# A change to a kernel

A Trainium2 kernel in raw Bass. Each change is traced through the code before it is run; then its result is given, and at the end why.

## The inputs

The reference program's inputs, by name, type and shape:

~~~text
x: float32 [64, 64, 512]
itok_B_0_6: int32 [64]
L0_cond_W: float32 [512, 512]
L0_cond_A: float32 [8, 16, 512]
L0_cond_Bm: float32 [8, 512, 16]
L0_cond_scalings: float32 [8]
L0_ffn_Wsh_up: float32 [2, 512, 256]
L0_ffn_Wsh_down: float32 [2, 256, 512]
L0_ffn_Wrt_up: float32 [16, 512, 256]
L0_ffn_Wrt_down: float32 [16, 256, 512]
L0_ffn_W_router: float32 [512, 16]
~~~

## The kernel

This version passes the check below. Parts that the changes do not touch are left out, as marked.

~~~python
from contextlib import ExitStack
import concourse.bass as bass
from concourse import mybir
F32 = mybir.dt.float32
BF16 = mybir.dt.bfloat16
F16 = mybir.dt.float16
I32 = mybir.dt.int32
U32 = mybir.dt.uint32
ALU = mybir.AluOpType
ACT = mybir.ActivationFunctionType
AX_X = mybir.AxisListType.X
RMAX = bass.bass_isa.ReduceOp.max
P = 128
B, S, H = 64, 64, 512
TOK = B * S
HK = H // P
D = 256
DM = D // P
E_SH, E_RT = 2, 16
K_TOP = 2
N_AD, RANK = 8, 16
AR = N_AD * RANK
assert AR == P
CHUNK = 256
NT = CHUNK // P
NB = CHUNK // S
NC = TOK // CHUNK
TT = TOK // P
EM = E_SH * DM
EARLY = 6
LATE = NC - EARLY
AHEAD = range(EARLY + 2, EARLY + 6)
NJ = (TOK * K_TOP + E_RT * (P - 1)) // P
# ... lines 34 to 40 stand in the diff
WE = 2 * (WU + WD)
SPLITS = 2 * (E_RT + 1)
A_HALF = NC // 2
SCALED = LIN_W, LIN_A, SH_UP, SH_DN, RT_UP, RT_DN, C_EARLY, C_ALL = range(8)
SH_FIRST, SH_REST, ROUTED = range(3)
# ... lines 46 to 48 left out
HEAD = 2 * (TOP + 1) + H.bit_length() - 1 - (TOP + 1)
assert EARLY == NC - EARLY - 4 and EARLY <= A_HALF and NC % 4 == 0 and NC == E_RT and EM == HK and NG == 8
def adaln_moe_kernel(nc, xT, x_rows, idx, WT, AT, BmT, scal, sh_up, sh_dn, rt_w, w_r, out):
    ctx = ExitStack()
    with ctx:
        def sb(name, shape, dt=F32):
            return ctx.enter_context(nc.sbuf_tensor(name, shape, dt))
        def sem(name):
            return ctx.enter_context(nc.semaphore(name))
        def sems(name, n=2):
            return [sem(f"{name}{s}") for s in range(n)]
        xc_dram = nc.dram_tensor("xc_dram", [TOK, H], F32, kind="Internal").ap()
        xcT_dram = nc.dram_tensor("xcT_dram", [NC, P, HK * CHUNK], F32, kind="Internal").ap()
        s_dram = nc.dram_tensor("s_dram", [TOK, H], F32, kind="Internal").ap()
        r_dram = nc.dram_tensor("r_dram", [NJ * P, H], F32, kind="Internal").ap()
        shw = sb("shw", [P, E_SH, WE], F16)
        rtw = sb("rtw", [P, E_RT + 1, WE], F16)
        def arrived(e):
            return rtw[:, bass.ds(e, 1), :].rearrange("p a n -> p (a n)").bitcast(F32)
        w_place, a_place = 13, 14
        w_in = arrived(w_place).rearrange("p (k h) -> p k h", k=HK)
        at_in = arrived(a_place)[:, 0:HK * AR].rearrange("p (k r) -> p k r", k=HK)
        spare = rtw[:, E_RT, :].bitcast(F32)
        condT_in = spare[:, 0:HK * CHUNK]
        xres = spare[:, HK * CHUNK:].rearrange("p (t h) -> p t h", t=NT)
# ... lines 74 to 80 stand in the diff
        tmp = sb("tmp", [P, EM * CHUNK])
        mid = [tmp[:, s * D:(s + 1) * D] for s in range(2)]
        xp = [v[:].bitcast(F16).rearrange("p (a k t) -> p a k t", a=2, k=HK) for v in (tmp, arena)]
        midT = [tmp[:, (2 + s) * D:(3 + s) * D].bitcast(F16).rearrange("p (a m t) -> p a m t", a=2, m=DM) for s in range(2)]
        region = sb("region", [P, HK * H + HK * AR + H + HK * E_RT])
        def carve(sizes):
            at, views = 0, []
            for shape, dt in sizes:
                n = 1
                for d in shape:
                    n *= d
                words = n * (4 if dt is F32 else 2) // 4
                v = region[:, at:at + words]
                at += words
                if dt is not F32:
                    v = v.bitcast(dt)
                if len(shape) == 2:
                    v = v.rearrange("p (a b) -> p a b", a=shape[0])
                if len(shape) == 3:
                    v = v.rearrange("p (a b c) -> p a b c", a=shape[0], b=shape[1])
                views.append(v)
            assert at <= HK * H + HK * AR + H + HK * E_RT
            return views
        wt, at_, bmt, wr = carve([((2, HK, H), F16), ((2, HK, AR), F16), ((H,), F32), ((HK, E_RT), F32)])
        acc0, acc1, pref = carve([((TT, E_RT), F32)] * 3)
# ... lines 106 to 113 stand in the diff
            return late[:, bass.ds(c * NT * H, n * NT * H)].rearrange("p (t h) -> p t h", h=H)
        def routed_row(slot, r, t):
            at = ((NC + slot * K_TOP + r) * NT + t) * H
            return late[:, at:at + H]
        ident = sb("ident", [P, P])
        lower = sb("lower", [P, P], BF16)
        ones = sb("ones", [P, P], BF16)
        iota_p = xam[1][:].bitcast(F16).rearrange("p (l n) -> p l n", n=GRP // 2)
        iota_e = sb("iota_e", [P, E_RT])
        tok_no = sb("tok_no", [P, TT], F16)
        part_i = sb("part_i", [P, 1], I32)
        part_f = sb("part_f", [P, 1])
        ad_i = sb("ad_i", [P, 1], I32)
# ... lines 127 to 129 left out
        idx_b = sb("idx_b", [P, B], I32)
# ... lines 131 to 134 left out
        best_i_c = [sb(f"best_i_c{s}", [P, NT, 8], U32) for s in range(2)]
# ... lines 136 to 143 left out
        hi_i, lo_i = [arena[:, at + n * K_TOP * TT:at + (n + 1) * K_TOP * TT].bitcast(I32)
                      .rearrange("p (r t) -> p r t", r=K_TOP) for n in range(2)]
        at += 2 * K_TOP * TT
        hi_f, lo_f = [arena[:, at + n * K_TOP * TT // 2:at + (n + 1) * K_TOP * TT // 2].bitcast(F16)
                      .rearrange("p (r t) -> p r t", r=K_TOP) for n in range(2)]
        cnt_i = sb("cnt_i", [P, E_RT], I32)
        tiles_i = sb("tiles_i", [P, E_RT], I32)
# ... lines 151 to 154 left out
        pos = sb("pos", [P, K_TOP, TT], I32)
        past = sb("past", [P, E_RT])
        tile_col = sb("tile_col", [P, 1])
        tile_e = sb("tile_e", [1, NJ_ALL // 2, 4], I32)
        tok = sb("tok", [P, NJ_ALL], I32)
# ... lines 160 to 163 left out
        expo = sb("expo", [P, len(SCALED)], I32)
        neg_expo = sb("neg_expo", [P, len(SCALED)], I32)
        scale = sb("scale", [P, len(SCALED)], I32)
        unscale = sb("unscale", [P, len(SCALED)], I32)
# ... lines 168 to 170 left out
        x_expo = [sb(f"x_expo{s}", [P, 1], I32) for s in range(2)]
        x_unscale = [sb(f"x_unscale{s}", [P, 1], I32) for s in range(2)]
        x_scale = [sb(f"x_scale{s}", [P, 1], I32) for s in range(2)]
        un_cond = [sb(f"un_cond{s}", [P, 1]) for s in range(2)]
# ... lines 175 to 186 stand in the diff
            sem("lot_max_ready"), sem("lot_sum_ready"), sem("largest_ready"), sem("reduced"), sem("scale_ready"), sem("un_ready"))
        w_half, w_split, c_chunk_ready = sem("w_half"), sem("w_split"), sem("c_chunk_ready")
# ... lines 189 to 195 stand in the diff
        lin_half, lin_split = sem("lin_half"), sem("lin_split")
        x_max_found, x_max_ready, x_reduced = sem("x_max_found"), sem("x_max_ready"), sem("x_reduced")
        x_expo_ready, x_scale_ready = sem("x_expo_ready"), sem("x_scale_ready")
        x_half, x_split = sem("x_half"), sem("x_split")
        act_loaded, act_used = sems("act_loaded"), sem("act_used")
        xa_ready, xam_ready = sem("xa_ready"), sem("xam_ready")
        cond_ready, rows_ready = sem("cond_ready"), sem("rows_ready")
        xpose_ready, condT_ready = sem("xpose_ready"), sem("condT_ready")
        rows_stored, condT_stored = sems("rows_stored"), sems("condT_stored")
        logit_ready, logit_copied, best_ready = sem("logit_ready"), sem("logit_copied"), sem("best_ready")
        place_found, top_ready = sem("place_found"), sem("top_ready")
        onehot_ready, prefix_ready = sem("onehot_ready"), sem("prefix_ready")
        shifted_ready, exp_ready = sem("shifted_ready"), sem("exp_ready")
        tile_col_ready, tile_row_ready = sem("tile_col_ready"), sem("tile_row_ready")
        place_ready, place_used, sorted_ready = sem("place_ready"), sem("place_used"), sem("sorted_ready")
        up_ready, gelu_ready = sem("up_ready"), sem("gelu_ready")
# ... lines 212 to 219 stand in the diff
        rrow_stored = sems("rrow_stored")
        y_loaded, e_loaded, c_r_loaded = sems("y_loaded"), sems("e_loaded"), sems("c_r_loaded", 4)
        half_weighed, weighed, e_half_weighed, e_weighed = (
            sem("half_weighed"), sem("weighed"), sem("e_half_weighed"), sem("e_weighed"))
        out_stored, e_stored = sem("out_stored"), sem("e_stored")
        block = ctx.enter_context(nc.Block())
        def flat(ap):
            return ap.rearrange("p k t -> p (k t)")
        def chunk_rows(dram, c):
            return dram[bass.ds(c * CHUNK, CHUNK), :].rearrange("(t p) h -> p t h", p=P)
        def chunk_T(dram, c):
# ... lines 231 to 236 stand in the diff
            return region[:, HK * H:HK * H + HK * CHUNK] if c % 2 == 0 and c < EARLY else condT_in
        def late_condT(s, c=None):
            if c in AHEAD:
                return (arena[:], xres.rearrange("p t h -> p (t h)"),
                        *[v[:].rearrange("p t h -> p (t h)") for v in rows])[c - AHEAD[0]]
            at = (NC + 4 * K_TOP + s) * NT * H
            return late[:, at:at + HK * CHUNK]
        def late_tmp(s):
            at = (NC + 4 * K_TOP + 2) * NT * H
            return late[:, at:at + EM * CHUNK] if s else tmp[:]
# ... lines 247 to 253 left out
        def _(sp):
# ... lines 255 to 273 left out
            def store_cond(c, s):
                sp.wait_ge(rows_ready, NT * c + NT)
                sp.dma_start(chunk_rows(xc_dram, c), rows[s][:]).then_inc(rows_stored[s], 16)
                sp.wait_ge(condT_ready, NT * c + NT)
                sp.dma_start(chunk_T(xcT_dram, c), flat(hid[s][:])).then_inc(condT_stored[s], 16)
# ... lines 279 to 296 left out
            with sp.Fori(E_RT // 4 - 1, A_HALF - 2) as i:
# ... lines 298 to 319 left out
            def store_early_sums(c):
                sp.wait_ge(shared_ready, NT * c + NT)
                sp.dma_start(chunk_rows(s_dram, c), rows[c % 2][:]).then_inc(rows_stored[c % 2], 16)
                if c + 1 < EARLY:
                    load_x(c + 1)
            sp.wait_ge(cond_ready, TT)
            for c in range(2, 5):
                next_condT(c)
            store_early_sums(0)
            next_condT(5)
# ... lines 330 to 337 stand in the diff
            for c in AHEAD:
                if c >= AHEAD[2]:
                    sp.wait_ge(rows_stored[c % 2], 16 * (A_HALF + EARLY // 2))
                sp.dma_start(late_condT(c % 2, c), chunk_T(xcT_dram, c)).then_inc(ahead_loaded, 16)
# ... lines 342 to 351 stand in the diff
                sp.wait_ge(actT_ready, 2 * i + s + 1)
                if 2 * i + s + 2 not in AHEAD:
                    load_condT(2 * i + s + 2, s, late_condT(s))
                sp.wait_ge(y_loaded[s], 16 * (i - EARLY // 2 + 1))
# ... lines 356 to 362 left out
            sp.wait_ge(r_dn_ready, NJ)
# ... lines 364 to 376 left out
            def store_early(k, n):
                sp.wait_ge(e_weighed, k + n)
                sp.dma_start(out[k * CHUNK:(k + n) * CHUNK, :].rearrange("(t p) h -> p t h", p=P),
# ... lines 380 to 397 left out
        def _(pool):
# ... lines 399 to 403 left out
            nc.gpsimd.memset(ident[:], 0.0).then_inc(masks, 1)
# ... lines 405 to 407 left out
            nc.gpsimd.affine_select(out=ident[:], in_=ident[:], compare_op=ALU.not_equal, fill=1.0, base=0,
# ... lines 409 to 420 left out
            for c in range(2, NC):
                x_reduce(c, c % 2)
                if c == NC // 2 + 1:
                    reduce_max(3, RT_UP, C_ALL)
            reduce_max(4, C_ALL, C_ALL + 1)
            pool.wait_ge(onehot_ready, 1)
            nc.gpsimd.iota(iota_j, [[1, NJ_ALL], [0, GRP]], base=0, channel_multiplier=0,
                           allow_small_or_imprecise_dtypes=True).then_inc(sort_iotas, 1)
            nc.gpsimd.iota(iota_p, [[1, P], [0, GRP // 2]], base=0, channel_multiplier=0,
                           allow_small_or_imprecise_dtypes=True).then_inc(sort_iotas, 1)
# ... lines 431 to 454 stand in the diff
                for r in range(K_TOP):
                    for t in range(NT):
                        n = c * NT + t
                        nc.gpsimd.indirect_dma_start(
                            out=routed_row(slot, r, t), out_offset=None, in_=r_dram,
                            in_offset=bass.IndirectOffsetOnAxis(ap=pos[:, r, n:n + 1].bitcast(U32), axis=0),
                        ).then_inc(c_r_loaded[slot], 16)
            pool.wait_ge(r_dn_ready, NJ)
            for s in range(2):
                pool.wait_ge(rrow_stored[s], 16 * (NJ_2 + 1 - s))
# ... lines 465 to 476 left out
        def _(act):
            def high(dst, src, n):
                nc.scalar.activation(dst, src, ACT.Copy, scale=col(scale, n).bitcast(F32)).then_inc(w_half, 1)
            def high_shared(u):
                part, place, n = shared_w(u)
                nc.scalar.activation(part(0), place, ACT.Copy, scale=col(scale, n).bitcast(F32)).then_inc(w_half, 1)
            def high_routed(e):
                act.wait_ge(w_split, 2 * e + 1)
                high(rtw[:, bass.ds(e, 1), UP_HI:UP_HI + WU].rearrange("p a n -> p (a n)"), arrived(e + 1)[:, 0:WU], RT_UP)
                act.wait_ge(w_split, 2 * e + 2)
                high(rtw[:, bass.ds(e, 1), DN_HI:DN_HI + WD].rearrange("p a n -> p (a n)"), arrived(e + 1)[:, WU:], RT_DN)
            def high_condT(c, s, n=C_ALL, early=False, place=None):
# ... lines 489 to 496 left out
                src, by = place or (early_condT(c) if early else late_condT(s, c)), col(scale, n).bitcast(F32)
                nc.scalar.activation(actT[s][:, 0], by_block(src), ACT.Copy, scale=by).then_inc(condT_half, 1)
            def lot_sums(e):
# ... lines 500 to 504 left out
                for u in range(2):
                    place = rtw[:, 0, u * WU:(u + 1) * WU] if e > 5 else shw[:, u, DN_LO:DN_LO + WD]
                    last = nc.scalar.activation(place, arrived(e + 1)[:, u * WU:(u + 1) * WU], ACT.Abs,
                                                accum_out=lot_max[:, u, e:e + 1])
                last.then_inc(lot_sum_ready, 1)
            def high_linear(dst, src, n):
                nc.scalar.activation(dst, src, ACT.Copy, scale=col(scale, n).bitcast(F32)).then_inc(lin_half, 1)
            def high_x(c, s):
                act.wait_ge(x_scale_ready, c - 1)
                act.wait_ge(act_used, c - 1)
                nc.scalar.activation(xp[s][:, 0], act_in[s][:], ACT.Copy, scale=x_scale[s][:].bitcast(F32)).then_inc(x_half, 1)
# ... lines 516 to 583 left out
            with act.Fori(A_HALF // 2 + 1, A_HALF - 1) as i:
# ... lines 585 to 588 left out
            def gelus(c, s, n=SH_REST, early=False, blocks=range(EM)):
# ... lines 590 to 594 left out
                for em in blocks:
                    act.wait_ge(up_ready, EM * c + em + 1)
                    nc.scalar.activation(place[:, em * CHUNK:(em + 1) * CHUNK], UP[em % 2][:, 0:CHUNK], ACT.Gelu,
                                         scale=col(un_up, n)).then_inc(gelu_ready, 1)
            def high_hid(c, s, n=SH_REST, early=False):
# ... lines 600 to 602 left out
                else:
                    act.wait_ge(down_ready, NT * c - NT)
                act.wait_ge(gelu_ready, EM * c + EM)
                nc.scalar.activation(hidT[s][:, 0], by_block(place), ACT.Copy, scale=col(to_mid, n)).then_inc(hid_half, 1)
# ... lines 607 to 623 left out
                high_hid(c, c % 2, SH_FIRST, early=True)
                if c + 2 < EARLY:
                    high_condT(c + 2, c % 2, C_EARLY, early=True)
            act.wait_ge(un_ready, 3)
# ... lines 628 to 657 stand in the diff
            r_rows(NJ - 1, NJ_2, 0)
            def late_step(c, s):
                gelus(c + 1, 1 - s)
# ... lines 661 to 666 stand in the diff
            for c in range(EARLY + 2, NC - 2):
                late_step(c, c % 2)
            gelus(NC - 1, 1)
            high_hid(NC - 1, 1)
        @block.vector
        def _(dve):
# ... lines 673 to 682 left out
            link(nc.vector.tensor_scalar(mask[:], idx_b[:], ad_f[:], sc_col[:], ALU.is_equal, ALU.mult))
            def mask_xa(c, s):
                dve.wait_ge(xa_ready, c + 1)
                nc.vector.tensor_tensor(
                    xam[s][:].rearrange("p (b t) -> p b t", b=NB), XA[:, 0:CHUNK].rearrange("p (b t) -> p b t", b=NB),
                    mask[:, bass.ds(c * NB, NB)].unsqueeze(2).to_broadcast([P, NB, S]), ALU.mult,
                ).then_inc(xam_ready, 1)
            def top(c, s):
# ... lines 691 to 693 left out
                nc.vector.tensor_copy(lg[:, bass.ds(c * NT, NT), :], lg_c[s][:])
# ... lines 695 to 697 left out
                nc.vector.tensor_copy(best[:, bass.ds(c * NT, NT), :], best_c[s][:, :, 0:K_TOP])
# ... lines 699 to 701 left out
                nc.vector.tensor_copy(chosen[:, :, bass.ds(c * NT, NT)],
                                      best_i_c[s][:, :, 0:K_TOP].rearrange("p t r -> p r t")).then_inc(top_ready, 1)
            def row_max(c, s):
                dve.wait_ge(rows_ready, NT * c + NT)
                nc.vector.tensor_reduce(c_chunk[:, bass.ds(c, 1)], rows[s][:].rearrange("p t h -> p (t h)"), AX_X, ALU.max,
                                        apply_absolute_value=True).then_inc(c_chunk_ready, 1)
            def lot_maxima(at):
                e = 4 * at[0] + at[1]
                dve.wait_ge(w_loaded[e], 16)
                nc.vector.tensor_reduce(lot_max[:, :, bass.ds(e, 1)].rearrange("p u a -> p (u a)"),
# ... lines 712 to 720 left out
            def result_scales(n, c, up, dn):
# ... lines 722 to 724 left out
                nc.vector.scalar_tensor_tensor(col(un_dn, n), col(un_up, n), float(1 << HEAD), col(unscale, dn).bitcast(F32),
                                               ALU.mult, ALU.mult).then_inc(un_ready, 1)
            def low(dst, src, n, hi, half):
                dve.wait_ge(w_half, half)
                nc.vector.scalar_tensor_tensor(dst, src, col(scale, n).bitcast(F32), hi, ALU.mult, ALU.subtract).then_inc(w_split, 1)
# ... lines 730 to 740 left out
            def x_scales(c, s):
# ... lines 742 to 746 left out
                nc.vector.tensor_scalar(x_scale[s][:], x_expo[s][:], -1.0, float((TOP + 2 * BIAS) * EXP_ONE),
                                        ALU.mult, ALU.add).then_inc(x_scale_ready, 1)
            def x_low(c, s):
                dve.wait_ge(x_half, c - 1)
                nc.vector.tensor_tensor(un_cond[s][:], x_unscale[s][:].bitcast(F32), col(unscale, LIN_W).bitcast(F32), ALU.mult)
                nc.vector.scalar_tensor_tensor(xp[s][:, 1], act_in[s][:], x_scale[s][:].bitcast(F32), xp[s][:, 0],
                                               ALU.mult, ALU.subtract).then_inc(x_split, 1)
# ... lines 754 to 773 left out
            def low_linear(dst, src, n, hi, half):
                dve.wait_ge(lin_half, half)
                nc.vector.scalar_tensor_tensor(dst, src, col(scale, n).bitcast(F32), hi, ALU.mult, ALU.subtract).then_inc(lin_split, 1)
# ... lines 777 to 808 left out
            nc.vector.tensor_reduce(col(largest, C_EARLY), c_chunk[:, 0:EARLY], AX_X, ALU.max).then_inc(largest_ready, 1)
            scales(3, RT_UP, C_ALL)
            result_scales(SH_FIRST, C_EARLY, SH_UP, SH_DN)
            def low_condT(c, s, place=None, n=C_ALL):
                dve.wait_ge(condT_half, c + 1)
                nc.vector.scalar_tensor_tensor(actT[s][:, 1], by_block(place or late_condT(s, c)), col(scale, n).bitcast(F32),
                                               actT[s][:, 0], ALU.mult, ALU.subtract).then_inc(actT_ready, 1)
            def low_early(c):
                low_condT(c, c % 2, early_condT(c), C_EARLY if c < EARLY else C_ALL)
            def low_early_hid(c):
                dve.wait_ge(hid_half, c + 1)
                nc.vector.scalar_tensor_tensor(hidT[c % 2][:, 1], by_block(tmp[:]), col(to_mid, SH_FIRST),
                                               hidT[c % 2][:, 0], ALU.mult, ALU.subtract).then_inc(hid_ready, 1)
            def add_x(c, tiles=range(NT)):
# ... lines 823 to 825 left out
                for t in tiles:
                    dve.wait_ge(down_ready, NT * c + t + 1)
                    nc.vector.scalar_tensor_tensor(rows[s][:, t, :], DOWN[t][:], col(un_dn, SH_FIRST), xres[:, t, :],
                                                   ALU.mult, ALU.add).then_inc(shared_ready, 1)
# ... lines 830 to 849 left out
            nc.vector.tensor_reduce(col(largest, C_ALL), c_chunk[:], AX_X, ALU.max).then_inc(largest_ready, 1)
# ... lines 851 to 861 left out
            while d < TT:
                nc.vector.tensor_copy(dst[:, 0:d, :], src[:, 0:d, :])
                link(nc.vector.tensor_tensor(dst[:, d:, :], src[:, d:, :], src[:, :TT - d, :], ALU.add))
                if d == 2:
                    link(nc.vector.tensor_tensor(lg[:], lg[:], best[:, :, 0:1].to_broadcast([P, TT, E_RT]), ALU.subtract))
                    nc.vector.tensor_tensor(best[:, :, 1:2], best[:, :, 1:2], best[:, :, 0:1], ALU.subtract).then_inc(shifted_ready, 1)
# ... lines 868 to 900 left out
            def places(g):
# ... lines 902 to 913 left out
                nc.vector.tensor_tensor(in_val[s], in_val[s], tok_no[:, at].unsqueeze(1).to_broadcast([P, NJ_ALL, GRP]),
                                        ALU.mult).then_inc(place_ready, 1)
# ... lines 916 to 929 left out
            scales(4, C_ALL, C_ALL + 1)
            result_scales(SH_REST, C_ALL, SH_UP, SH_DN)
            result_scales(ROUTED, C_ALL, RT_UP, RT_DN)
# ... lines 933 to 935 left out
            nc.vector.tensor_scalar(tok[:], INV[:, 0:NJ_ALL], float(TOK // 2), None, ALU.add).then_inc(sorted_ready, 1)
            add_x(3, range(1))
            low_early(5)
            low_early_hid(4)
# ... lines 940 to 949 stand in the diff
                nc.vector.tensor_scalar(midT[s][:, 0], src, col(to_mid, ROUTED), None, ALU.mult).then_inc(midT_half, 1)
# ... lines 951 to 969 stand in the diff
            link(nc.vector.reciprocal(gate[:, 0, :], zsum[:]))
            link(nc.vector.tensor_tensor(gate[:, 1, :], gate[:, 0, :], best[:, :, 1], ALU.mult))
            def low_hid(c, s):
                dve.wait_ge(hid_half, c + 1)
                nc.vector.scalar_tensor_tensor(hidT[s][:, 1], by_block(late_tmp(s)), col(to_mid, SH_REST),
                                               hidT[s][:, 0], ALU.mult, ALU.subtract).then_inc(hid_ready, 1)
            def add_routed(c, r, slot, signal):
                for t in range(NT):
                    y = sum_rows(c)[:, t, :]
                    last = nc.vector.scalar_tensor_tensor(y, routed_row(slot, r, t), gate[:, r, bass.ds(c * NT + t, 1)], y,
                                                          ALU.mult, ALU.add)
                last.then_inc(signal, 1)
            def weigh(c, slot, m, n, half, done):
# ... lines 983 to 985 left out
                add_routed(c, 1, slot, done)
            def weigh_late(i, s, last=False):
                m = i - EARLY // 2 + 1
                dve.wait_ge(y_loaded[s], 16 * m)
                slot, nth = (2 + s, EARLY // 2 + 1) if last else (s, m)
                weigh(2 * i + s, slot, nth, 2 * i + s - EARLY + 1, half_weighed, weighed)
            def add_shared(c, first=False):
# ... lines 993 to 996 left out
                for t in range(NT):
                    dve.wait_ge(down_ready, NT * c + t + 1)
                    y = sum_rows(c)[:, t, :]
                    nc.vector.scalar_tensor_tensor(y, DOWN[t][:], col(un_dn, SH_REST), y, ALU.mult, ALU.add).then_inc(shared_ready, 1)
# ... lines 1001 to 1025 left out
        def _(pe):
            mm = nc.tensor.matmul
            PASSES = ((0, 0), (0, 1), (1, 0))
            def adapter_inputs(c, i, s, first=False, whole=False):
# ... lines 1030 to 1035 left out
                for k in range(HK):
                    for n, (ap, bp) in enumerate(PASSES[0:1] if whole else PASSES):
                        last = mm(XA[:, 0:CHUNK], at_in[:, k, :] if whole else at_[:, ap, k, :],
                                  act_in[s][:, k, :] if whole else xp[s][:, bp, k, :],
                                  start=(k == 0 and n == 0), stop=(k == HK - 1 and (whole or n == 2)))
                last.then_inc(xa_ready, 1)
            def cond_products(c, s, t, whole=False):
# ... lines 1043 to 1045 left out
                for k in range(HK):
                    for n, (ap, bp) in enumerate(PASSES[0:1] if whole else PASSES):
                        last = mm(COND[NT * s + t][:], act_in[s][:, k, at] if whole else xp[s][:, ap, k, at],
                                  w_in[:, k, :] if whole else wt[:, bp, k, :], start=(k == 0 and n == 0), stop=False)
                if t == NT - 1:
                    last.then_inc(act_used, 1)
            def adapter_products(c, s):
                pe.wait_ge(xam_ready, c + 1)
                for t in range(NT):
                    mm(COND[NT * s + t][:], xam[s][:, t * P:(t + 1) * P], bmt, start=False, stop=True).then_inc(cond_ready, 1)
            def cond_transposes(c, s, first=False):
                for t in range(NT):
# ... lines 1058 to 1060 left out
                    for k in range(HK):
                        last = nc.tensor.transpose(XPOSE[t][:, k * P:(k + 1) * P], rows[s][:, t, k * P:(k + 1) * P], ident[:])
                    last.then_inc(xpose_ready, 1)
            def router_products(c, s, first=False):
# ... lines 1065 to 1067 left out
                for t in range(NT):
                    for k in range(HK):
                        last = mm(LOGIT[:, t * E_RT:(t + 1) * E_RT], hid[s][:, k, t * P:(t + 1) * P], wr[:, k, :],
                                  start=(k == 0), stop=(k == HK - 1))
                last.then_inc(logit_ready, 1)
# ... lines 1073 to 1091 left out
            def prefix_products():
                pe.wait_ge(onehot_ready, 1)
                mm(PRE[:], lower[:], oh_sum[:].rearrange("p t e -> p (t e)"), start=True, stop=True)
                mm(TOT[:], ones[:], oh_sum[:].rearrange("p t e -> p (t e)"), start=True, stop=True).then_inc(prefix_ready, 1)
            def tile_expert_product():
                pe.wait_ge(tile_col_ready, 1)
                mm(TILE_E[0:1, 0:NJ_ALL + 2], tile_col[:], ident[:, 0:NJ_ALL + 2], start=True, stop=True).then_inc(tile_row_ready, 1)
            def inversion_products(g):
                pe.wait_ge(place_ready, g + 1)
                for n in range(GRP):
                    last = mm(INV[:, 0:NJ_ALL], in_part[g % 2][:, :, n], in_val[g % 2][:, :, n],
                              start=(g == 0 and n == 0), stop=(g == NG - 1 and n == GRP - 1))
                last.then_inc(place_used, 1)
            def shared_up(i, s, first=False, blocks=range(EM)):
                c = 2 * i + s
                pe.wait_ge(actT_ready, c + 1)
                for em in blocks:
# ... lines 1109 to 1111 left out
                    for k in range(HK):
                        for n, (wp, xp) in enumerate(PASSES):
                            w0 = (UP_HI, UP_LO)[wp] + k * D + m * P
                            last = mm(UP[em % 2][:, 0:CHUNK], shw[:, e, w0:w0 + P], actT[s][:, xp, k, :],
                                      start=(k == 0 and n == 0), stop=(k == HK - 1 and n == 2))
                    last.then_inc(up_ready, 1)
            def shared_down(i, s, first=False, tiles=range(NT)):
                c = 2 * i + s
                pe.wait_ge(hid_ready, c + 1)
                for t in tiles:
                    if not first:
                        pe.wait_ge(shared_ready, NT * c - NT + t + 1)
                    for em in range(EM):
                        for n, (xp, wp) in enumerate(PASSES):
                            w0 = (DN_HI, DN_LO)[wp] + em % DM * H
                            last = mm(DOWN[t][:], hidT[s][:, xp, em, t * P:(t + 1) * P], shw[:, em // DM, w0:w0 + H],
                                      start=(em == 0 and n == 0), stop=(em == EM - 1 and n == 2))
                    last.then_inc(down_ready, 1)
# ... lines 1130 to 1139 left out
            shared_down(0, 0, first=True, tiles=range(1))
            shared_up(0, 1, blocks=range(3, EM))
            shared_down(0, 0, first=True, tiles=range(1, NT))
            for t in range(NT):
                shared_up(1, 0, blocks=range(2 * t, 2 * t + 2))
                shared_down(0, 1, tiles=range(t, t + 1))
# ... lines 1146 to 1150 left out
            for t in range(NT):
                shared_down(1, 0, tiles=range(t, t + 1))
                inversion_products(2 + t)
            for t in range(NT):
                shared_up(2, 0, blocks=range(2 * t, 2 * t + 2))
                inversion_products(4 + 2 * t)
                inversion_products(5 + 2 * t)
# ... lines 1158 to 1182 stand in the diff
                pe.wait_ge(r_gelu_ready, j + 1)
                if not first:
                    pe.wait_ge(midT_ready, j - 1)
                for m in range(DM):
                    last = nc.tensor.transpose(R_MT[s][:, m * P:(m + 1) * P], mid[s][:, m * P:(m + 1) * P], ident[:])
                last.then_inc(midT_psum, 1)
            def r_down(j, s, e, first=False):
                pe.wait_ge(midT_ready, j + 1)
                if not first:
                    pe.wait_ge(rrow_ready, j - 1)
                for m in range(DM):
                    for n, (xp, wp) in enumerate(PASSES):
                        w0 = (DN_HI, DN_LO)[wp] + m * H
                        last = mm(R_DN[s][:], midT[s][:, xp, m, :], rtw[:, bass.ds(e, 1), w0:w0 + H].rearrange("p a h -> p (a h)"),
                                  start=(m == 0 and n == 0), stop=(m == DM - 1 and n == 2))
                last.then_inc(r_dn_ready, 1)
# ... lines 1199 to 1238 stand in the diff
            r_down(NJ - 1, 0, e[2])
            shared_up(EARLY // 2, 0, blocks=range(1, EM))
            pe.wait_ge(rrow_ready, NJ)
            with pe.Fori(EARLY // 2, A_HALF - 1) as i:
                shared_up(i, 1)
                shared_down(i, 0)
                shared_up(i + 1, 0)
                shared_down(i, 1)
            shared_up(A_HALF - 1, 1)
            shared_down(A_HALF - 1, 0)
            shared_down(A_HALF - 1, 1)
def kernel(x, itok_B_0_6, L0_cond_W, L0_cond_A, L0_cond_Bm, L0_cond_scalings, L0_ffn_Wsh_up, L0_ffn_Wsh_down,
# ... lines 1251 to 1257 left out
    a = np.asarray(L0_cond_A).reshape(AR, H)
    arrays = {
        "xT": np.ascontiguousarray(x.reshape(NC, CHUNK, HK, P).transpose(0, 3, 2, 1)).reshape(NC, P, HK * CHUNK),
        "x_rows": np.ascontiguousarray(x.reshape(TOK, H)),
        "idx": np.asarray(itok_B_0_6),
        "WT": blocks(np.asarray(L0_cond_W).T, 1, HK, H)[:, 0],
        "AT": blocks(a.T, 1, HK, AR)[:, 0],
        "BmT": np.ascontiguousarray(np.asarray(L0_cond_Bm).transpose(0, 2, 1)).reshape(AR, H),
        "scal": np.repeat(np.asarray(L0_cond_scalings), RANK).reshape(AR, 1),
        "sh_up": blocks(L0_ffn_Wsh_up, E_SH, HK, D).reshape(P, E_SH * WU),
        "sh_dn": blocks(L0_ffn_Wsh_down, E_SH, DM, H).reshape(P, E_SH * WD),
        "rt_w": np.concatenate([blocks(L0_ffn_Wrt_up, E_RT, HK, D).reshape(P, E_RT, WU),
                                blocks(L0_ffn_Wrt_down, E_RT, DM, H).reshape(P, E_RT, WD)], axis=2),
# ... lines 1271 to 1276 left out
    out = nc.dram_tensor("out", [TOK, H], F32, kind="ExternalOutput").ap()
    adaln_moe_kernel(nc, *args, out)
    r = run_bass_kernel_spmd(nc, [arrays], core_ids=[0])
    return r.results[0]["out"].reshape(B, S, H)
~~~

## The check

Each version is built for the chip and then run in the instruction-level simulator with its race detector on. The run must end, and the outputs must be finite and agree with the reference within bounds. A version can fail by a data race, a semaphore race, a deadlock, NaN or inf, wrong values, a read of memory that it has not written, or a refusal by the build. The simulator fills memory that was never written with NaN and refuses most reads of bytes that still belong to an earlier tile.

## Change 1, to the kernel above

~~~diff
--- before.py
+++ after.py
@@ -34,7 +34,12 @@
 NJ_2 = NJ // 2
 NJ_ALL = NJ + 1
 assert NJ % 2 == 1
+assert NJ % 6 == 1
 GRP = 8
+RING = 3
+TURN = 2 * RING
+FIRST = RING + 1
+TURNS = NJ // TURN
 NG = TT // GRP * K_TOP
 WU, WD = HK * D, DM * H
 UP_HI, UP_LO, DN_HI, DN_LO = 0, WU, 2 * WU, 2 * WU + WD
@@ -74,7 +79,8 @@
         act_in = [sb(f"act_in{s}", [P, HK, CHUNK]) for s in range(2)]
         rows = [sb(f"rows{s}", [P, NT, H]) for s in range(2)]
         hid = [sb(f"hid{s}", [P, HK, CHUNK]) for s in range(2)]
-        xam = [sb(f"xam{s}", [P, CHUNK]) for s in range(2)]
+        xam_both = sb("xam", [P, 2 * CHUNK])
+        xam = [xam_both[:, s * CHUNK:(s + 1) * CHUNK] for s in range(2)]
         actT = [v[:].rearrange("p k t -> p (k t)").bitcast(F16).rearrange("p (a k t) -> p a k t", a=2, k=HK) for v in act_in]
         hidT = [v[:].rearrange("p k t -> p (k t)").bitcast(F16).rearrange("p (a k t) -> p a k t", a=2, k=EM) for v in hid]
         arena = sb("arena", [P, HK * CHUNK])
@@ -106,8 +112,12 @@
         inv_bufs = carve([((P, GRP), F16), ((NJ_ALL, GRP), F16)] * 2 + [((NJ_ALL, GRP), F16)])
         in_part, in_val, iota_j = inv_bufs[0:4:2], inv_bufs[1:4:2], inv_bufs[4]
         assert (2 * GRP * P + 3 * GRP * NJ_ALL) // 2 <= HK * H
-        routed_bufs = carve([((H,), F32), ((2, HK, P), F16), ((H,), F32)] * 2)
-        xg, xgT, rrow = routed_bufs[0::3], routed_bufs[1::3], routed_bufs[2::3]
+        routed_bufs = carve([((H,), F32)] * RING + [((2, H), F16)] * 2 + [((H,), F32)])
+        xg = routed_bufs[0:RING]
+        xh = routed_bufs[RING:RING + 2] + [xam_both[:].bitcast(F16).rearrange("p (a h) -> p a h", a=2)]
+        halves = [v[:].rearrange("p k t -> p (k t)")[:, n * H:(n + 1) * H] for v in hid for n in range(2)]
+        xgT = [v.bitcast(F16).rearrange("p (a k t) -> p a k t", a=2, k=HK) for v in halves[0:RING]]
+        rrow = [routed_bufs[RING + 2], halves[RING]]
         late = rtw[:].rearrange("p e n -> p (e n)").bitcast(F32)
         assert (NC + 4 * K_TOP) * NT * H + (2 * HK + EM) * CHUNK <= E_RT * WE // 2
         def sum_rows(c, n=1):
@@ -175,12 +185,12 @@
         w_to_a = sb("w_to_a", [P, 1])
         def col(v, n):
             return v[:, n:n + 1]
-        slot_idx = [sb(f"slot_idx{s}", [P, 1], I32) for s in range(2)]
+        slot_idx = [sb(f"slot_idx{s}", [P, 1], I32) for s in range(RING)]
         bank = [ctx.enter_context(nc.psum_tensor(f"bank{i}", [P, 512], F32)) for i in range(8)]
         XA, COND, XPOSE, LOGIT = bank[0], bank[1:3] + bank[6:8], bank[3:5], bank[5]
         PRE, TOT, INV, TILE_E = bank[6], bank[7], bank[0], bank[5]
         UP, DOWN = bank[1:3], bank[3:5]
-        R_XT, R_UP, R_MT, R_DN = [bank[0], bank[5]], bank[6:8], bank[2:0:-1], bank[3:5]
+        R_UP, R_MT, R_DN = bank[6:8], bank[2:0:-1], bank[3:5]
         w_adapters, w_mask, w_cond, w_shared = sem("w_adapters"), sem("w_mask"), sem("w_cond"), sem("w_shared")
         w_loaded = sems("w_loaded", E_RT)
         lot_max_ready, lot_sum_ready, largest_ready, reduced, scale_ready, un_ready = (
@@ -189,7 +199,7 @@
         ahead_loaded = sem("ahead_loaded")
         condT_loaded, condT_half, actT_ready = sems("condT_loaded"), sem("condT_half"), sem("actT_ready")
         hid_half, hid_ready = sem("hid_half"), sem("hid_ready")
-        xgT_half, midT_half = sem("xgT_half"), sem("midT_half")
+        xh_half, midT_half = sem("xh_half"), sem("midT_half")
         iotas, masks, consts = sem("iotas"), sem("masks"), sem("consts")
         sort_iotas, val_found = sem("sort_iotas"), sem("val_found")
         v_step = sem("v_step")
@@ -212,8 +222,8 @@
         down_ready, shared_ready = sem("down_ready"), sem("shared_ready")
         x_loaded = sem("x_loaded")
         idx_first, idx_ready = sem("idx_first"), sem("idx_ready")
-        xg_loaded = sems("xg_loaded")
-        xgT_psum, xgT_ready = sem("xgT_psum"), sem("xgT_ready")
+        xg_loaded = sems("xg_loaded", RING)
+        xh_first, xh_ready, xgT_loaded = sem("xh_first"), sem("xh_ready"), sems("xgT_loaded", RING)
         r_up_ready, r_gelu_ready = sem("r_up_ready"), sem("r_gelu_ready")
         midT_psum, midT_ready = sem("midT_psum"), sem("midT_ready")
         r_dn_ready, rrow_ready = sem("r_dn_ready"), sem("rrow_ready")
@@ -231,6 +241,8 @@
             return dram[bass.ds(c, 1)].rearrange("a p n -> p (a n)")
         def tile_rows(dram, n):
             return dram[bass.ds(n * P, P), :]
+        def turn(i, m):
+            return TURN * i + m, m % RING, 2 * i + m // RING
         def early_condT(c):
             if c == 0:
                 return tmp[:]
@@ -330,8 +342,23 @@
             for c in range(1, 3):
                 store_early_sums(c)
             next_condT(EARLY)
-            for c in range(3, EARLY):
-                store_early_sums(c)
+            def transpose_x(i, m, done=None):
+                j, r, n = turn(i, m)
+                if isinstance(i, int) and j < RING:
+                    sp.wait_ge(down_ready, NT * EARLY - NT if m < 2 else NT * EARLY)
+                sp.wait_ge(sorted_ready, 1)
+                if isinstance(i, int) and j < FIRST:
+                    sp.wait_ge(xh_first, j + 1)
+                else:
+                    sp.wait_ge(xh_ready, done)
+                sp.dma_start_transpose(xgT[r].rearrange("p a k t -> p (a k) t"),
+                                       xh[r].rearrange("p a h -> p (a h)")).then_inc(xgT_loaded[r], 16)
+            store_early_sums(3)
+            transpose_x(0, 0)
+            transpose_x(0, 1)
+            store_early_sums(4)
+            transpose_x(0, 2)
+            store_early_sums(5)
             next_condT(EARLY + 1)
             sp.wait_ge(sorted_ready, 1)
             sp.wait_ge(shared_ready, NT * EARLY)
@@ -342,10 +369,20 @@
             def store_r(j, s):
                 sp.wait_ge(rrow_ready, j + 1)
                 sp.dma_start(tile_rows(r_dram, j), rrow[s]).then_inc(rrow_stored[s], 16)
-            with sp.Fori(0, NJ_2) as i:
-                for s in range(2):
-                    store_r(2 * i + s, s)
-            store_r(NJ - 1, 0)
+            def move_step(i, m):
+                j = TURN * i + m
+                if not (isinstance(i, int) and j == 0):
+                    store_r(j - 1, (m - 1) % 2)
+                transpose_x(i + (m + RING) // TURN, (m + RING) % TURN, j)
+            for m in range(TURN):
+                move_step(0, m)
+            with sp.Fori(1, TURNS - 1) as i:
+                for m in range(TURN):
+                    move_step(i, m)
+            for m in range(NJ - RING - TURN * (TURNS - 1)):
+                move_step(TURNS - 1, m)
+            for j in range(NJ - RING - 1, NJ):
+                store_r(j, j % 2)
             def load_y(c, s):
                 sp.dma_start(sum_rows(c), chunk_rows(x_rows, c)).then_inc(y_loaded[s], 16)
             def late_loads(i, s):
@@ -431,24 +468,26 @@
             pool.wait_ge(sorted_ready, 1)
             for s in range(2):
                 pool.wait_ge(rows_stored[s], 16 * A_HALF)
-            def gather(i, s, first):
-                j = 2 * i + s
+            def gather(i, m):
+                j, r, n = turn(i, m)
+                first = isinstance(i, int) and j < 2 * RING + 1
                 copied = idx_first if first else idx_ready
                 if not first:
-                    pool.wait_ge(xgT_psum, j - 1)
-                nc.gpsimd.tensor_copy(slot_idx[s][:], tok[:, bass.ds(j, 1)]).then_inc(copied, 1)
+                    pool.wait_ge(xh_ready, j - RING - FIRST + 1)
+                elif j >= RING:
+                    pool.wait_ge(xh_first, j - RING + 1)
+                nc.gpsimd.tensor_copy(slot_idx[r][:], tok[:, bass.ds(j, 1)]).then_inc(copied, 1)
                 pool.wait_ge(sorted_ready, 1)
-                pool.wait_ge(copied, j + 1 if first else j - 1)
+                pool.wait_ge(copied, j + 1 if first else j - 2 * RING)
                 nc.gpsimd.indirect_dma_start(
-                    out=xg[s], out_offset=None, in_=xc_dram,
-                    in_offset=bass.IndirectOffsetOnAxis(ap=slot_idx[s][:].bitcast(U32), axis=0),
-                ).then_inc(xg_loaded[s], 16)
-            for s in range(2):
-                gather(0, s, True)
-            with pool.Fori(1, NJ_2) as i:
-                for s in range(2):
-                    gather(i, s, False)
-            gather(NJ_2, 0, False)
+                    out=xg[r], out_offset=None, in_=xc_dram,
+                    in_offset=bass.IndirectOffsetOnAxis(ap=slot_idx[r][:].bitcast(U32), axis=0),
+                ).then_inc(xg_loaded[r], 16)
+            for m in range(TURN + 1):
+                gather(0, m)
+            with pool.Fori(1, TURNS) as i:
+                for m in range(TURN):
+                    gather(i, m + 1)
             def gather_back(c, slot, used=None, before=0):
                 if used is not None:
                     pool.wait_ge(used, before)
@@ -628,30 +667,37 @@
             def r_gelu(j, s):
                 act.wait_ge(r_up_ready, j + 1)
                 nc.scalar.activation(mid[s], R_UP[s][:, 0:D], ACT.Gelu, scale=col(un_up, ROUTED)).then_inc(r_gelu_ready, 1)
-            def r_high(j, s):
-                act.wait_ge(xgT_psum, j + 1)
-                nc.scalar.activation(xgT[s][:, 0], R_XT[s][:].rearrange("p (k t) -> p k t", k=HK), ACT.Copy,
-                                     scale=col(scale, C_ALL).bitcast(F32)).then_inc(xgT_half, 1)
+            def r_high(i, m):
+                j, r, n = turn(i, m)
+                act.wait_ge(xg_loaded[r], 16 * (n + 1))
+                if not (isinstance(i, int) and j < RING):
+                    act.wait_ge(xgT_loaded[r], 16 * n)
+                nc.scalar.activation(xh[r][:, 0], xg[r], ACT.Copy, scale=col(scale, C_ALL).bitcast(F32)).then_inc(xh_half, 1)
             def r_rows(j, i, s, first=False):
                 if not first:
                     act.wait_ge(rrow_stored[s], 16 * i)
                 act.wait_ge(r_dn_ready, j + 1)
                 nc.scalar.activation(rrow[s], R_DN[s][:], ACT.Copy, scale=col(un_dn, ROUTED)).then_inc(rrow_ready, 1)
-            def r_step(j, i, s, first=False):
-                r_gelu(j, s)
-                r_high(j + 2, s)
-                if not (first and j == 0):
-                    r_rows(j - 1, i - 1 + s, 1 - s, first and j < 3)
+            def r_step(i, m):
+                j = TURN * i + m
+                r_gelu(j, m % 2)
+                r_high(i + (m + RING) // TURN, (m + RING) % TURN)
+                if not (isinstance(i, int) and j == 0):
+                    r_rows(j - 1, RING * i + (m - 1) // 2, (m - 1) % 2, isinstance(i, int) and j < 3)
             r_high(0, 0)
             high_condT(EARLY, 0, early=True)
-            r_high(1, 1)
-            for j in range(4):
-                r_step(j, j // 2, j % 2, first=True)
-            with act.Fori(2, NJ_2 - 1) as i:
-                for s in range(2):
-                    r_step(2 * i + s, i, s)
-            r_step(NJ - 3, NJ_2 - 1, 0)
+            r_high(0, 1)
+            r_high(0, 2)
+            for m in range(TURN):
+                r_step(0, m)
+            with act.Fori(1, TURNS - 1) as i:
+                for m in range(TURN):
+                    r_step(i, m)
+            for m in range(NJ - RING - TURN * (TURNS - 1)):
+                r_step(TURNS - 1, m)
             high_condT(EARLY + 1, 1, place=early_condT(EARLY + 1))
+            r_gelu(NJ - RING, (NJ - RING) % 2)
+            r_rows(NJ - RING - 1, (NJ - RING - 1) // 2, (NJ - RING - 1) % 2)
             for j in range(NJ - 2, NJ):
                 r_gelu(j, j % 2)
                 r_rows(j - 1, (j - 1) // 2, (j - 1) % 2)
@@ -661,6 +707,7 @@
                 high_condT(c + 2, s)
                 high_hid(c + 1, 1 - s)
             gelus(EARLY, 0)
+            act.wait_ge(rrow_stored[1], 16 * NJ_2)
             high_hid(EARLY, 0)
             for s in range(2):
                 late_step(EARLY + s, s)
@@ -940,10 +987,12 @@
             add_x(3, range(1, NT))
             low_early_hid(5)
             add_x(4, range(1))
-            def low_xgT(j, s):
-                dve.wait_ge(xgT_half, j + 1)
-                nc.vector.scalar_tensor_tensor(xgT[s][:, 1], R_XT[s][:].rearrange("p (k t) -> p k t", k=HK),
-                                               col(scale, C_ALL).bitcast(F32), xgT[s][:, 0], ALU.mult, ALU.subtract).then_inc(xgT_ready, 1)
+            def low_x(i, m):
+                j, r, n = turn(i, m)
+                first = isinstance(i, int) and j < FIRST
+                dve.wait_ge(xh_half, j + 1)
+                nc.vector.scalar_tensor_tensor(xh[r][:, 1], xg[r], col(scale, C_ALL).bitcast(F32), xh[r][:, 0],
+                                               ALU.mult, ALU.subtract).then_inc(xh_first if first else xh_ready, 1)
             def split_midT(j, s):
                 dve.wait_ge(midT_psum, j + 1)
                 src = R_MT[s][:, 0:D].rearrange("p (m t) -> p m t", m=DM)
@@ -951,19 +1000,24 @@
                 dve.wait_ge(midT_half, j + 1)
                 nc.vector.scalar_tensor_tensor(midT[s][:, 1], src, col(to_mid, ROUTED), midT[s][:, 0],
                                                ALU.mult, ALU.subtract).then_inc(midT_ready, 1)
-            low_xgT(0, 0)
+            low_x(0, 0)
             add_x(4, range(1, NT))
-            low_xgT(1, 1)
+            low_x(0, 1)
+            low_x(0, 2)
             add_x(5)
             low_early(EARLY)
-            with dve.Fori(0, NJ_2 - 1) as i:
-                for s in range(2):
-                    low_xgT(2 * i + s + 2, s)
-                    split_midT(2 * i + s, s)
-            low_xgT(NJ - 1, 0)
-            split_midT(NJ - 3, 0)
+            def split_step(i, m):
+                low_x(i + (m + RING) // TURN, (m + RING) % TURN)
+                split_midT(TURN * i + m, m % 2)
+            for m in range(TURN):
+                split_step(0, m)
+            with dve.Fori(1, TURNS - 1) as i:
+                for m in range(TURN):
+                    split_step(i, m)
+            for m in range(NJ - RING - TURN * (TURNS - 1)):
+                split_step(TURNS - 1, m)
             low_condT(EARLY + 1, 1, early_condT(EARLY + 1))
-            for j in range(NJ - 2, NJ):
+            for j in range(NJ - RING, NJ):
                 split_midT(j, j % 2)
             dve.wait_ge(exp_ready, 1)
             link(nc.vector.tensor_reduce(zsum[:], lg[:], AX_X, ALU.add))
@@ -1158,25 +1212,20 @@
             shared_down(1, 1)
             shared_up(2, 1)
             shared_down(2, 0)
-            def r_transpose_x(j, i, s, first=False):
-                pe.wait_ge(xg_loaded[s], 16 * (i + 1))
-                if not first:
-                    pe.wait_ge(xgT_ready, j - 1)
-                for k in range(HK):
-                    last = nc.tensor.transpose(R_XT[s][:, k * P:(k + 1) * P], xg[s][:, k * P:(k + 1) * P], ident[:])
-                last.then_inc(xgT_psum, 1)
             def r_experts(i):
                 return nc.values_load_multi_w_load_instructions(
                     tile_e[0:1, bass.ds(i, 1), 0:4].rearrange("p a m -> p (a m)"), engines=(mybir.EngineType.PE,), min_val=0, max_val=E_RT - 1,
                     skip_runtime_bounds_check_because="a count of experts, cut off at the last one by the vector engine")[1]
-            def r_up(j, s, e, first=False):
-                pe.wait_ge(xgT_ready, j + 1)
+            def r_up(i, m, e, first=False):
+                j, r, n = turn(i, m)
+                s = m % 2
+                pe.wait_ge(xgT_loaded[r], 16 * (n + 1))
                 if not first:
                     pe.wait_ge(r_gelu_ready, j - 1)
                 for k in range(HK):
                     for n, (xp, wp) in enumerate(PASSES):
                         w0 = (UP_HI, UP_LO)[wp] + k * D
-                        last = mm(R_UP[s][:, 0:D], xgT[s][:, xp, k, :], rtw[:, bass.ds(e, 1), w0:w0 + D].rearrange("p a d -> p (a d)"),
+                        last = mm(R_UP[s][:, 0:D], xgT[r][:, xp, k, :], rtw[:, bass.ds(e, 1), w0:w0 + D].rearrange("p a d -> p (a d)"),
                                   start=(k == 0 and n == 0), stop=(k == HK - 1 and n == 2))
                 last.then_inc(r_up_ready, 1)
             def r_transpose_mid(j, s, first=False):
@@ -1199,40 +1248,31 @@
             pe.wait_ge(w_split, SPLITS)
             pe.wait_ge(sorted_ready, 1)
             pe.wait_ge(gelu_ready, EM * EARLY)
-            def r_round(i, first=False):
-                e = r_experts(i)
-                for s in range(2):
-                    j = 2 * i + s
-                    r_down(j, s, e[s], first)
-                    r_transpose_mid(j + 1, 1 - s, first and s == 0)
-                    r_up(j + 2, s, e[2 + s])
-                    r_transpose_x(j + 4, i + 2, s)
-            for s in range(2):
-                r_transpose_x(s, 0, s, first=True)
-                shared_down(2, 1, tiles=range(s, s + 1))
+            def r_round(i, m, e, first=False):
+                j, s = TURN * i + m, m % 2
+                r_down(j, s, e[s], first)
+                r_transpose_mid(j + 1, 1 - s, first and m == 0)
+                r_up(i + (m + 2) // TURN, (m + 2) % TURN, e[2 + s])
+            def r_turn(i, first=False):
+                for m in range(0, TURN, 2):
+                    e = r_experts(RING * i + m // 2)
+                    r_round(i, m, e, first and m == 0)
+                    r_round(i, m + 1, e, first and m == 0)
+            shared_down(2, 1)
             e = r_experts(0)
             r_up(0, 0, e[0], first=True)
-            r_transpose_x(2, 1, 0)
             r_transpose_mid(0, 0, first=True)
-            r_up(1, 1, e[1], first=True)
-            r_transpose_x(3, 1, 1)
+            r_up(0, 1, e[1], first=True)
             pe.wait_ge(shared_ready, NT * EARLY)
-            for i in range(2):
-                r_round(i, first=(i == 0))
-            with pe.Fori(2, NJ_2 - 2) as i:
-                r_round(i)
-            e = r_experts(NJ_2 - 2)
-            r_down(NJ - 5, 0, e[0])
-            r_transpose_mid(NJ - 4, 1)
-            r_up(NJ - 3, 0, e[2])
-            r_transpose_x(NJ - 1, NJ_2, 0)
-            r_down(NJ - 4, 1, e[1])
-            r_transpose_mid(NJ - 3, 0)
-            r_up(NJ - 2, 1, e[3])
+            r_turn(0, first=True)
+            with pe.Fori(1, TURNS - 1) as i:
+                r_turn(i)
+            for m in range(0, TURN - 2, 2):
+                e = r_experts(RING * (TURNS - 1) + m // 2)
+                r_round(TURNS - 1, m, e)
+                r_round(TURNS - 1, m + 1, e)
             e = r_experts(NJ_2 - 1)
-            r_down(NJ - 3, 0, e[0])
-            r_transpose_mid(NJ - 2, 1)
-            r_up(NJ - 1, 0, e[2])
+            r_round(TURNS - 1, TURN - 2, e)
             r_down(NJ - 2, 1, e[1])
             r_transpose_mid(NJ - 1, 0)
             shared_up(EARLY // 2, 0, blocks=range(1))
~~~

### Trace

1. Hunks in order.
- Constants: `RING=3`, `TURN=6`, `FIRST=4`, `TURNS=NJ//6`.
- `xam` becomes two slices of one tensor `xam_both`.
- `routed_bufs` is recarved. `xh` (3), `xgT` (in `hid`) and `rrow[1]` (in `hid`) are placed anew.
- `slot_idx` grows to 3, and `R_XT` (banks 0, 5) goes.
- Semaphores: `xh_half`, `xh_first`, `xh_ready`, `xgT_loaded[3]`, `xg_loaded[3]`; `xgT_psum` and `xgT_ready` go.
- SP: `transpose_x` and `move_step`, woven into the early stores.
- Pool: `gather` over three slots.
- ACT: `r_high` splits before the transpose, loops run in turns of six, and a new wait on `rrow_stored[1]` is added.
- DVE: `low_x`, `split_step`.
- PE: no x transposes; `r_up`, `r_round` and `r_turn` are rewritten.

2. Numbers. NJ = (8192+2032)//128 = 79, 79%6 = 1, TURNS = 13, NJ_2 = 39, NJ_ALL = 80. Both asserts hold.

3. Carving. The region has 2048+512+512+64 = 3136 words. The new use is xg 0-1536, xh0 1536-2048, xh1 2048-2560, rrow0 2560-3072, which fits. `xam_both` is 512 words, or 1024 F16 = (2, 512). Each `hid` tensor has 1024 words, so four halves of 512 give `xgT[0..2]` and `rrow[1]`; each xgT is 2·4·128 F16, exactly 512 words. SBUF growth is one 4-byte `slot_idx`.

4. Do old contents die before the new writes? `xg` covers the inversion buffers and `acc0/acc1/pref`; gathers wait for `sorted_ready`, issued after INV is complete. `xh0` overlaps `in_val[1]` and `iota_j`, and `xh[2]` overlaps `iota_p`; each is written only after an `xg_loaded`, hence after `sorted_ready`. `xh1` and `rrow0` overlap condT of chunk 4 (2048-3072), which `low_early(4)` reads. PE `shared_up` of chunk 4 waits `actT_ready` 5, and ACT's gelu of chunk 4 waits for that up product, ahead of `r_high(0, 1)` on the same queue. Closed.

5. Is `hid` free when the transposes land? Chunk 4 uses hidT[0]; tiles 0 and 1 wait `down_ready` 12-2 = 10, all of chunk 4. Tile 2 goes into hid[1] and waits 12, all of chunk 5. Tile 3 is behind those. `rrow[1]` is first written by `r_rows(1)` after `r_dn_ready` 2, and PE issues that after `shared_down(2, 1)`; the Trainium skill's TensorE page says matmuls start and complete in program order. Closed.

6. Legality of the transpose. `xh[r]` as [128, (a h)=1024] F16 goes to [128, 8, 128]. Block a·4+k of the output receives columns a·512+k·128 onward, which is what `xgT[r][:, xp, k, :]` wants. The Trainium skill's DMA page asks for HWDGE, SBUF destination, 2-byte dtype, partitions a multiple of 16 and 32-byte alignment: SP, SBUF, F16, 128, and 2048-byte pieces meet that if the tensors' bases are aligned. All printed transposes come from SP, so the two-stream corruption does not arise there. The builder's acceptance of the 3-D output form is not stated.

7. `xh` counters. Tiles 0-3 increment `xh_first`; tile t ≥ 4 makes `xh_ready` t-3. `move_step` at j transposes j+3 with done=j: equal to t-3. For j=0 the tile is 3, so it waits `xh_first` 4. At j=75 tile 78 waits 75. Correct.

8. Is `xgT[r]` free for tile j+3? It must follow `r_up(j)`. The wait on tile j+3's split leads to ACT `r_high(j+3)`, which sits after `r_gelu(j)`, which waits `r_up_ready` j+1. This covers j=0 as well. Closed.

9. Is `xh[r]` free for `r_high(j)`? It waits `xgT_loaded[r]` ≥ 16n, n=j//3: tile 3 waits 16, tile 40 (r=1, n=13) waits 208, tile 78 waits 416. These are exactly the earlier transposes of the slot. The next transpose of a slot follows that wait, so no two share the semaphore in flight. Closed.

10. Gathers. j=0..6 are static and use `idx_first`; j=3..6 wait `xh_first` 1..4, that is tile j-3. From j=7 the wait is `xh_ready` j-6, again tile j-3, and `idx_ready` j-6, starting at 1. `Fori(1, 13)` with m+1 gives 7..78; the old loop plus its `gather(NJ_2, 0)` tail shows the end is exclusive. `low_x(j-3)` also follows ACT's read of that xg and the landed gather, so `slot_idx[r]` is free too.

11. ACT trips. `r_step` at j calls `r_rows(j-1, 3i+(m-1)//2, ...)`; for i=1, m=0 it is row 5, count 2, slot 1. Correct. The loop covers 6..71 and the tail 72..75, with `r_high` reaching 78. Then gelu 76 and row 75 (37, slot 1), gelu 77 and row 76, gelu 78 and row 77, and row 78 with count 39. All 79 rows appear once.

12. PE trips. `r_turn(0)` gives downs 0..5 and ups 2..7; the loop ends at down 71 and up 73. The tail takes pairs 36 and 37 (downs 72-75, ups 74-77), then pair 38: `r_down(76)`, mid 77, `r_up` with turn(13, 0) = tile 78, slot 0, n=26, and expert e[2]. Then downs 77 and 78. Parity of `m` matches j because TURN is even. Only downs 0 and 1 skip `rrow_ready`. `r_experts` is called three times per loop body, so PE holds more loaded values; the register budget is not printed.

13. Deadlock at the start? SP `transpose_x(0, 0)` needs `low_x(0)`, after `add_x(4, range(1))`, whose x was requested in `store_early_sums(3)`, already issued. `transpose_x(0, 1)` needs `low_x(1)` after the rest of `add_x(4)`. `store_early_sums(4)` then loads x for chunk 5. `transpose_x(0, 2)` needs `down_ready` 12, which needs `shared_ready` 10 and `hid_ready` 6, both earlier on DVE. `low_x(2)` precedes `add_x(5)`. `r_high(0, 1)` follows `high_condT(EARLY, 0)`, whose load SP issued before the transposes. No cycle.

14. Deadlock in a middle trip, j=40? `r_gelu(40)` needs transpose 40, issued in `move_step(37)` after row 36; ACT writes row 36 in `r_step(37)`. `r_rows(39)` needs `r_down(39)`, hence split 39, behind `low_x(42)`, whose high half is in `r_step(39)`. All earlier. At the end DVE pauses at `low_condT(EARLY + 1)` after split 75, while ACT needs only row 74 to reach `high_condT(7)`. Closed.

15. Late reuse of `hid`. `high_hid(EARLY, 0)` overwrites xgT[0]; ACT has already passed gelu 78, so every `r_up` is complete. `rrow[1]` is covered by `act.wait_ge(rrow_stored[1], 16 * NJ_2)`: 39 odd stores, tiles 1..77, match. `low_hid` waits `hid_half`, behind that wait. SP stores 75..78 in its tail, so the wait can be met.

16. Arithmetic. Splitting before the transpose applies the same scale and subtraction to the same elements. `low_x` has SBUF operands of full partitions, F32 and F16.

17. Forecast. No fault found. The riskiest new access is the transpose into `xgT` inside `hid`, closed by the `down_ready` waits for the first three tiles and by `r_gelu(j)` before `r_high(j+3)` afterwards. What remains open is builder acceptance of the transpose form and the register count. The forecast is a pass.

Verdict before the run: it passes the check (chance of passing: 80 in 100).

### Result

The version passed the check. It also gave the right result on a Trainium2 chip.

## Why change 1 passed

A near version deadlocked:

~~~text
DeadlockException: Deadlock detected!
simulate(): machine quiescent with 10 timeline(s) still parked — deadlock:
  The program has branches, so an instruction said to be still to come may never run.
  Core 0: PL is stuck at I-579 (TensorCopy, kernel.py:479): xh_first (Sem190) is 3 and must be >= 4. Everything found on this core that adds to it has run; DVE I-2580 (TensorScalarPtr, kernel.py:994) is the last in program order.
  Core 0: SP is stuck at I-261 (DmaTransposeAnt, kernel.py:354): xh_first (Sem190) is 3 and must be >= 4. Everything found on this core that adds to it has run; DVE I-2580 (TensorScalarPtr, kernel.py:994) is the last in program order.
[cut]
~~~

From that version to this one:

~~~diff
--- before.py
+++ after.py
@@ -1010,5 +1010,7 @@
                 low_x(i + (m + RING) // TURN, (m + RING) % TURN)
                 split_midT(TURN * i + m, m % 2)
-            with dve.Fori(0, TURNS - 1) as i:
+            for m in range(TURN):
+                split_step(0, m)
+            with dve.Fori(1, TURNS - 1) as i:
                 for m in range(TURN):
                     split_step(i, m)
~~~

The easiest place to break is the choice of semaphore in `low_x`: `first = isinstance(i, int) and j < FIRST`, then `xh_first if first else xh_ready`. The choice depends on the Python type of `i` as well as on the tile. FIRST is 4, so tiles 0 to 3 must come from calls with a plain integer. Tiles 0 to 2 are the direct calls `low_x(0, 0)` to `low_x(0, 2)`. Tile 3 comes from the first `split_step`, and `for m in range(TURN): split_step(0, m)` makes it an integer call. So `xh_first` reaches 4, and tiles from 4 on take `xh_ready` to t-3.

The near version ran that turn inside `dve.Fori(0, TURNS - 1)`. There `i` is a loop value, so tile 3 raised `xh_ready` and `xh_first` stopped at 3. The message shows this: `xh_first` "is 3 and must be >= 4", everything found that adds to it has run. SP is held at the transpose of tile 3, the one transpose that needs 4. PL is held at a TensorCopy, by the count `j - RING + 1` the one of `gather(0, 6)`. The rule comes from the code and the message.

The trace in hindsight. The forecast was right. Step 7 decided it: tiles 0 to 3 on `xh_first`, later ones at t-3 on `xh_ready`, with step 10 matching the gathers (waits 1 to 4, then j-6). Both counts recompute correctly. Step 7 did not quote `split_step(0, m)`, which makes tile 3 count on `xh_first`; the closure is right but leaves out the line that protects it.

Step 4 relies partly on ACT lines left out for the order of the chunk 4 gelu. The result settles the doubts of steps 6, 12 and 17, builder acceptance of the transpose form and the PE registers; the correct chip result supports the transpose layout there too. The trace named no second fault.

To carry over. When a helper picks its semaphore by `isinstance(i, int)`, check on each engine that every trip counted on the first semaphore is unrolled with a plain integer, and compare its final count with the largest wait on it.
